# A change to a kernel

A Trainium2 kernel in raw Bass. Each change is traced through the code before it is run; then its result is given, and at the end why.

## The inputs

The reference program's inputs, by name, type and shape:

~~~text
x: float32 [2, 2048, 512]
cond_1024: float32 [2, 512]
L0_cond_Wx: float32 [512, 512]
L0_cond_Wh: float32 [512, 512]
L0_cond_b: float32 [512]
L0_ffn_w1: float32 [2048, 512]
L0_ffn_b1: float32 [2048]
L0_ffn_w2: float32 [512, 2048]
L0_ffn_b2: float32 [512]
~~~

## The kernel

This version passes the check below. Parts that the changes do not touch are left out, as marked.

~~~python
from contextlib import ExitStack
import concourse.bass as bass
from concourse import mybir
ALU = mybir.AluOpType
ACT = mybir.ActivationFunctionType
F32 = mybir.dt.float32
BF16 = mybir.dt.bfloat16
F16 = mybir.dt.float16
U16 = mybir.dt.uint16
I16 = mybir.dt.int16
I32 = mybir.dt.int32
AX_X = mybir.AxisListType.X
AX_XY = mybir.AxisListType.XY
AX_XYZ = mybir.AxisListType.XYZ
P = 128
BATCH, T, D, F = 2, 2048, 512, 2048
KT = D // P
FT = F // P
COLS = P
CHUNKS = COLS // BATCH
STEPS = T // CHUNKS
SEAM = COLS - BATCH
GUESS = 20
FIXED = 12
assert FIXED % 4 == 0 and STEPS % 2 == 0
F16_BOUND = 60000.0
LEFT_OUT = 2.0 ** -11
WH_SCALE = 256.0
SEAM_TOL = 2.0 ** -17
GTOK = 512
NTOK = BATCH * T
GROUPS = NTOK // GTOK
SLOTS_PER_GROUP = GTOK // COLS
FIRST_GROUP = (STEPS - GUESS) // SLOTS_PER_GROUP
assert FIRST_GROUP * SLOTS_PER_GROUP == STEPS - GUESS == FIXED
X_ORDER = tuple((i + FIRST_GROUP) % GROUPS for i in range(GROUPS))
HALF = GTOK // 2
SUM_BANK, CROSS_BANK = 2, 3
GUESS_FROM = 15
def chain_bank(i):
    return (i + 1) % 2
def guess_of(n):
    step = STEPS - GUESS + (n - GUESS_FROM) // 2
    return step if n >= GUESS_FROM and (n - GUESS_FROM) % 2 == 0 and step < STEPS else None
KEPT, SPILL = 4, 3
LAST = 4
HELD = (8, 9, 10, 11)
PLACE = {0: 0, 1: 1, 2: 2, 3: 3, 5: 0, 6: 1, 7: 2}
SPILLED = (5, 6, 7)
TURNS = (1, 5, 6, 7, 3, 0, 2, LAST)
TOKENS = (5, 3, 6, 4, 7, 0, 1, 2)
def tokens(g):
    return TOKENS[g]
STORED_AT = {1: 1, 5: 0, 6: 3, 7: 0, 3: 3, 0: 0, 2: 2}
Q_SLOT = {6: 5, 7: 4, 3: 0, 0: 1, 2: 2, LAST: 6}
AHEAD = 2
assert GROUPS == KEPT + SPILL + 1
QUARTERS = 4
PAIRS = FT // 2
LAST_TURN = GROUPS - 1
SECOND_UNCHECKED = 2
ORDER = (LAST, 3, 0, 1, 2, 5, 6, 7)
# ... lines 63 to 68 stand in the diff
SCALE_ROW_BANK, SCALE_BANK = 0, 1
ROW_BANK, COUNT_BANK = 7, 7
BESIDE_FIX = {4: (0, 3), 5: (3, 6), 6: (6, 9), 7: (9, 12), 8: (12, 15), 9: (15, 18),
              10: (18, 20), 11: (20, 23), 12: (23, 26)}
def holder_of(i):
    before = [e for e in range(i) if FIRST_BANK[e] == FIRST_BANK[i]]
    return before[-1] if before else None
def first_tile(i):
    return (i + 2) % FT
ACC_RING = 4
LATE = HELD[0]
SCALED_PAIRS = (GROUPS - 1) * PAIRS + LATE // 2
EPS = 1e-8
ROUND = 1.5 * 2.0 ** 23
ACT_MAX = 255.0
W_MIN, W_MAX = -128.0, 127.0
LOWEST = -1.0e30
BITS_UNIT = 2.0 ** -24
HQ_RING = 8
OWN = (0, 4, 8, 12)
Y_RING = KT
TOGETHER = 3
IDLE_START = 7
IDLE_HIDDEN = (4, 4)
IDLE_BANK = 7
SPARE_BANK, HIDDEN_BANK = 4, 5
SEAM_LINKS = 4
def rnn_ffn_program(nc, xT, h0T, wx, wh, bT, w1, b1T, w2, b2T, ident, yT):
    with ExitStack() as ctx:
        def sb(name, shape, dt):
            return ctx.enter_context(nc.sbuf_tensor(name, shape, dt))
        def sem(name):
            return ctx.enter_context(nc.semaphore(name))
        arena_words = (STEPS * KT * COLS + (1 + STEPS) * D + FT * GTOK
                       + HQ_RING * GTOK // 2 + GTOK)
        arena = sb("arena", [P, arena_words], F32)
        def part(at, words, dtype=F32):
            area = arena[:, at:at + words]
            return area if dtype == F32 else area.bitcast(dtype)
        xw_words = STEPS * KT * COLS
        xw_area = part(0, xw_words)
        xw = xw_area.rearrange("p (s k c) -> p s k c", s=STEPS, k=KT)
        q_words = GROUPS * KT * GTOK // 2
        q_ints = part(0, q_words, U16).rearrange("p (g k t) -> p g k t", g=GROUPS, k=KT)
        q = part(0, q_words, F16).rearrange("p (g k t) -> p g k t", g=GROUPS, k=KT)
        states_flat = part(xw_words, (1 + STEPS) * D)
        states = states_flat.rearrange("p (s k c) -> p s k c", k=KT, c=COLS)
        x_in = states_flat[:, D:D + KT * NTOK].rearrange("p (g k t) -> p g k t", g=GROUPS, k=KT)
        work = xw_words + (1 + STEPS) * D
        fixed_words = FIXED * KT * COLS
        fixed_flat = part(work, fixed_words)
        fixed = fixed_flat.rearrange("p (s k c) -> p s k c", k=KT, c=COLS)
        wx_sb = part(work, 2048).rearrange("p (k n) -> p k n", k=KT)
        w_in = part(work + 2048, 4096).rearrange("p (a n) -> p a n", a=2)
        assert fixed_words == 2048 + 4096
        after_fixed = work + fixed_words
        wh_sb = part(after_fixed, 2048).rearrange("p (k n) -> p k n", k=KT)
        wh_high = part(after_fixed + 2048, 1024, F16).rearrange("p (k n) -> p k n", k=KT)
        guess = part(after_fixed + 3072, 512, F16).rearrange("p (a k c) -> p a k c", a=2, k=KT)
        error = guess
        idle_in = part(after_fixed + 3584, GTOK // 2, BF16)
        seam_diff = part(after_fixed + 3584, 512).rearrange("p (k c) -> p k c", k=KT)
        error_first = part(after_fixed + 3584, GTOK // 2, F16).rearrange("p (k c) -> p k c", k=KT)
        def error_of(t):
            return error_first if t == 0 else error[:, t % 2]
        keep_words = FT * GTOK
        keep_at = xw_words + D - keep_words
        assert keep_at + KEPT * keep_words == work + keep_words
        keep_flat = part(keep_at, KEPT * keep_words)
        keep = keep_flat.rearrange("p (g f t) -> p g f t", g=KEPT, f=FT)
        rings = work + keep_words
        hidden = part(rings, HQ_RING * GTOK // 2, U16).rearrange("p (r t) -> p r t", r=HQ_RING)
        hq = part(rings, HQ_RING * GTOK // 2, F16).rearrange("p (r t) -> p r t", r=HQ_RING)
        q_second_ints = part(rings, KT * GTOK // 2, U16).rearrange("p (k t) -> p k t", k=KT)
        q_second = part(rings, KT * GTOK // 2, F16).rearrange("p (k t) -> p k t", k=KT)
        first_at = xw_words + D
        assert first_at == keep_at + STORED_AT[TURNS[0]] * keep_words
        q_first_ints = part(first_at, KT * GTOK // 2, U16).rearrange("p (k t) -> p k t", k=KT)
        q_first = part(first_at, KT * GTOK // 2, F16).rearrange("p (k t) -> p k t", k=KT)
        u_own = part(rings + HQ_RING * GTOK // 2, GTOK, I16).rearrange(
# ... lines 149 to 158 stand in the diff
                  + [keep_at + 3 * keep_words + n * quarter_words for n in range(QUARTERS)]
                  + [keep_at + n * quarter_words for n in range(QUARTERS)]
                  + [keep_at + keep_words + n * quarter_words for n in range(2)])
        def fetched_pair(g, f):
            at = places[SPILLED.index(g) * QUARTERS + f // QUARTERS] + f % QUARTERS * GTOK
            return part(at, 2 * GTOK).rearrange("p (e t) -> p e t", e=2)
        def kept_at(g, f):
            if g in SPILLED:
                return places[SPILLED.index(g) * QUARTERS + f // QUARTERS] + f % QUARTERS * GTOK
            return keep_at + g * keep_words + f * GTOK
        def whole_half(g, c):
            at = kept_at(g, c * HALF_F)
            assert kept_at(g, c * HALF_F + QUARTERS) == at + quarter_words
            return part(at, HALF_F * GTOK, F16).rearrange("p (a w e z) -> p a w e z", w=2, e=2, z=GTOK)
        def whole_ints(g, pair):
            return part(kept_at(g, 2 * pair), GTOK, U16).rearrange("p (e t) -> p e t", e=2)
        def whole_part(g, c, t):
            return whole_half(g, c)[:, :, 0, :, t * HALF:(t + 1) * HALF]
        def whole_sum(g, m):
            held = whole_half(g, (m - 1) // 2)[:, :, 1, (m - 1) % 2, :]
            return held.rearrange("p a (e u) -> p a e u", e=2)
        y_scaled = part((last_tiles + KT) * GTOK, GTOK)
        assert (last_tiles + KT + 1) * GTOK <= keep_at
        assert Q_SLOT[LAST] * KT * GTOK // 2 >= last_tiles * GTOK
        w1_words = sb("w1_words", [P, KT * F // 2], F32)
        w1t = w1_words[:, :].bitcast(F16).rearrange("p (k f) -> p k f", k=KT)
        wx_sums = w1_words[:, 0:4 * 2 * HALF].rearrange("p (i k n) -> p i k n", i=4, k=2)
        w2t = sb("w2t", [P, FT, D], F16)
        w1_ints = w2t
        x_done = x_in[:, X_ORDER[2]:X_ORDER[2] + 2]
        assert X_ORDER[3] == X_ORDER[2] + 1
        w2_ints = x_done.bitcast(F16).rearrange("p g k t -> p (g k t)").rearrange(
            "p (i f) -> p i f", i=KT)
        w2_words = HALF_F * HALF // 2
        assert 4 * w2_words == KT * F // 2
        def w2_part(c, r):
            return w2t[:, c * HALF_F:(c + 1) * HALF_F, r * HALF:(r + 1) * HALF]
        def w2_sum(m):
            area = w1_words[:, m * w2_words:(m + 1) * w2_words].bitcast(F16)
            return area.rearrange("p (f n) -> p f n", f=HALF_F)
        def last_at(f):
            return f if f < HELD[0] else f - len(HELD)
        def last_pair(f):
            return last_keep[:, last_at(f):last_at(f) + 2, :]
        spill = nc.dram_tensor("spill", (SPILL, P, keep_words), F32, kind="Internal").ap()
        id32 = sb("id32", [P, P], F32)
        ones = sb("ones", [1, P], F32)
        b_sb = sb("b_sb", [P, KT], F32)
        b1_sb = sb("b1_sb", [P, FT], F32)
        b2_sb = sb("b2_sb", [P, KT], F32)
        w1_absmax = sb("w1_absmax", [P, FT], F32)
        w1_scale = sb("w1_scale", [P, FT], F32)
        w1_inv = sb("w1_inv", [P, FT], F32)
        w2_absmax = sb("w2_absmax", [P, KT], F32)
        w2_scale = sb("w2_scale", [P, KT], F32)
        w2_inv = sb("w2_inv", [P, KT], F32)
        slot_max = sb("slot_max", [P, 2 + STEPS], F32)
        seam_max = sb("seam_max", [P, 3], F32)
        wh_max = sb("wh_max", [P, 1], F32)
        error_max = sb("error_max", [P, 1], F32)
        stat = sb("stat", [P, 1], F32)
        stat_row = sb("stat_row", [1, 1], F32)
        seam_over = sb("seam_over", [P, 4], F32)
        guess_row = sb("guess_row", [1, 1], F32)
        ones_col = sb("ones_col", [P, 1], F32)
        redo_flag = sb("redo_flag", [1, 1], I32)
        s_in = sb("s_in", [P, 1], F32)
        s_in_inv = sb("s_in_inv", [P, 1], F32)
        hid_max = sb("hid_max", [P, 1], F32)
        s_hid = sb("s_hid", [P, 1], F32)
        s_hid_inv = sb("s_hid_inv", [P, 1], F32)
        s1 = sb("s1", [P, FT], F32)
        s1_inv = sb("s1_inv", [P, FT], F32)
        s1_bits = sb("s1_bits", [P, FT], F32)
        late_max = sb("late_max", [P, FT - LATE], F32)
        hid_parts = sb("hid_parts", [P, SCALED_PAIRS + FT - LATE], F32)
        bq1 = sb("bq1", [P, FT], F32)
        t1 = sb("t1", [P, FT], F32)
        scale1 = sb("scale1", [P, FT], F32)
        bias1 = sb("bias1", [P, FT], F32)
# ... lines 239 to 250 left out
        x_landed = [sem(f"x_landed{i}") for i in range(2)]
        w_landed = [sem(f"w_landed{i}") for i in range(2)]
        w_in_free = sem("w_in_free")
        idle_set = sem("idle_set")
        ones_set = sem("ones_set")
        wh_link = sem("wh_link")
        wh_split = sem("wh_split")
        w_link = sem("w_link")
        w1_turned = sem("w1_turned")
        w2_turned = sem("w2_turned")
        xw_acc = sem("xw_acc")
        xw_kept = sem("xw_kept")
        x_sums_ready = sem("x_sums_ready")
        wx_sums_ready = sem("wx_sums_ready")
        product = {n: sem(f"product{n}") for n in range(1, 8)}
        kept_p1 = sem("kept_p1")
        kept_p16 = sem("kept_p16")
        kept_p167 = sem("kept_p167")
        kept_10 = sem("kept_10")
        added_00 = sem("added_00")
        added_01 = sem("added_01")
        added_11 = sem("added_11")
        bits_set = sem("bits_set")
        guess_laid = sem("guess_laid")
        guess_z = sem("guess_z")
        guess_ready = sem("guess_ready")
        z_ready = sem("z_ready")
        sum_ready = sem("sum_ready")
        state_ready = sem("state_ready")
        fix_bits_set = sem("fix_bits_set")
        fixed_laid = sem("fixed_laid")
        fixed_z = sem("fixed_z")
        fixed_ready = sem("fixed_ready")
        error_ready = sem("error_ready")
        error_link = sem("error_link")
        fixed_copied = sem("fixed_copied")
        seams_moved = sem("seams_moved")
        stat_link = sem("stat_link")
        stat_ready = sem("stat_ready")
        stat_turned = sem("stat_turned")
        row_ready = sem("row_ready")
        stat_spread = sem("stat_spread")
        seams_judged = sem("seams_judged")
        seams_counted = sem("seams_counted")
        row_known = sem("row_known")
        row_spread = sem("row_spread")
        again_link = sem("again_link")
        q_again = sem("q_again")
        second_again = sem("second_again")
        scales_again = sem("scales_again")
        made_again = sem("made_again")
        kept_again = sem("kept_again")
        flag_ready = sem("flag_ready")
        flag_seen = sem("flag_seen")
        repair_begun = sem("repair_begun")
        sc_link = sem("sc_link")
        first_kept = sem("first_kept")
        q_ready = sem("q_ready")
        acc_ready = sem("acc_ready")
        half_ready = sem("half_ready")
        acc_seen = sem("acc_seen")
        acc_kept = sem("acc_kept")
        spare_kept = sem("spare_kept")
        kept_seen = sem("kept_seen")
        spilled = [sem(f"spilled{n}") for n in range(QUARTERS)]
        fetched = [sem(f"fetched{n}") for n in range(QUARTERS)]
        hid_ready = sem("hid_ready")
        hid_spread = sem("hid_spread")
        sums_scale_ready = sem("sums_scale_ready")
        scales1_ready = sem("scales1_ready")
        scales2_ready = sem("scales2_ready")
        relu_ready = sem("relu_ready")
        own_rounded = sem("own_rounded")
        own_ready = sem("own_ready")
        whole_made = sem("whole_made")
        whole_sums = sem("whole_sums")
        w2_sums = sem("w2_sums")
        quarter_made = sem("quarter_made")
        quarter_taken = sem("quarter_taken")
        hq_used = sem("hq_used")
# ... lines 331 to 337 stand in the diff
        xT_v = xT.rearrange("(k p) (g t) -> g p k t", p=P, t=GTOK)
        yT_v = yT.rearrange("(k p) (g t) -> g k p t", p=P, t=GTOK)
# ... lines 340 to 345 stand in the diff
            with engine.If(flag != 0):
                with engine.Fori(1, CHUNKS) as r:
                    again = load_flag(engine)
                    with engine.If(again != 0):
                        repair(r)
                then()
        def wx_part(c, r):
            return wx_sb[:, 2 * c:2 * c + 2, r * HALF:(r + 1) * HALF]
        def x_part(i, c, t):
            return x_in[:, X_ORDER[i], 2 * c:2 * c + 2, t * HALF:(t + 1) * HALF]
        def x_sum(i, n):
            if n == 3:
                return x_part(i, 0, 1)
            if i < GROUPS - 2:
                free = xw_area[:, X_ORDER[GROUPS - 2 + i % 2] * KT * GTOK:][:, 0:KT * GTOK]
            else:
                free = x_in[:, X_ORDER[i - (GROUPS - 2)]].rearrange("p k t -> p (k t)")
            at = (1, 2, 4).index(n) * 2 * HALF
            return free[:, at:at + 2 * HALF].rearrange("p (k t) -> p k t", k=2)
        def xw_part(i, r, t):
            first = X_ORDER[i] * SLOTS_PER_GROUP + t * (SLOTS_PER_GROUP // 2)
            return xw[:, first:first + SLOTS_PER_GROUP // 2, 2 * r:2 * r + 2, :]
        block = ctx.enter_context(nc.Block())
        @block.sync
        def _(sp):
            wx_v = wx.rearrange("(k p) n -> k p n", p=P)
            for k in range(KT):
                nc.sync.dma_start(wx_sb[:, k, :], wx_v[k]).then_inc(wx_in[k], 16)
            nc.sync.dma_start(b_sb[:, :], bT).then_inc(small_in, 16)
            nc.sync.dma_start(id32[:, :], ident).then_inc(small_in, 16)
            def load_x(i, par, first=False):
                if not first:
                    sp.wait_ge(x_landed[par], (i - 2) * 8 if par == 0 else (i - 1) * 8)
                nc.sync.dma_start(x_in[:, X_ORDER[i]], xT_v[X_ORDER[i]]).then_inc(x_landed[par], 16)
            def load_w(g, par, piece):
                sp.wait_ge(w_in_free, g + 1)
                nc.sync.dma_start(*piece).then_inc(w_landed[par], 16)
            def w1_piece(i, par):
                return w_in[:, par, :].rearrange("p (a d) -> p a d", a=4), w1_v[i]
            load_x(1, 1, first=True)
            load_w(0, 0, w1_piece(0, 0))
            load_x(2, 0, first=True)
            nc.sync.dma_start(wh_sb[:, :, :], wh.rearrange("(k p) n -> p k n", p=P)).then_inc(wh_in, 16)
            load_w(1, 1, w1_piece(1, 1))
            load_x(3, 1)
            load_x(4, 0)
            load_w(2, 0, w1_piece(2, 0))
            load_x(5, 1)
            load_w(3, 1, w1_piece(3, 1))
            load_x(6, 0)
            load_w(4, 0, (w_in[:, 0, :], w2_v[0]))
            load_x(7, 1)
            for i in range(5, GROUPS):
                load_w(i, i % 2, (w_in[:, i % 2, :], w2_v[i - 4]))
            sp.wait_ge(product[3], GROUPS - 1)
            sp.wait_ge(w_in_free, 2 + KT)
            for n in range(FT):
                nc.sync.dma_start_transpose(w1t[:, :, n * P:(n + 1) * P],
                                            w1_ints[:, n, :]).then_inc(w1_turned, 16)
            sp.wait_ge(w1_turned, 16 * FT)
            sp.wait_ge(w_in_free, 2 + 2 * KT)
            for i in range(KT):
                nc.sync.dma_start_transpose(w2t[:, :, i * P:(i + 1) * P],
                                            w2_ints[:, i, :]).then_inc(w2_turned, 16)
            piece = keep_words // QUARTERS
            per = PAIRS // QUARTERS
            for s, g in enumerate(SPILLED):
                for n in range(QUARTERS):
                    sp.wait_ge(acc_kept, ACC_RING + TURNS.index(g) * PAIRS + (n + 1) * per)
                    if s > 0:
                        sp.wait_ge(spilled[n], 16 * s)
# ... lines 417 to 422 stand in the diff
                    sp.wait_ge(relu_ready, PAIRS - len(OWN))
                    sp.wait_ge(own_ready, len(OWN))
                elif k < 2 + QUARTERS:
# ... lines 426 to 432 stand in the diff
                nc.sync.dma_start(part(places[k], quarter_words),
                                  spill[s, :, n * piece:(n + 1) * piece]).then_inc(fetched[n], 16)
            def store(n):
                for d in range(KT):
# ... lines 437 to 460 stand in the diff
        def _(pool):
            nc.gpsimd.dma_start(states[:, 0, :, 0:BATCH], h0T).then_inc(h0_in, 16)
            nc.gpsimd.dma_start(b1_sb[:, :], b1T).then_inc(b12_in, 16)
            nc.gpsimd.dma_start(b2_sb[:, :], b2T).then_inc(b12_in, 16)
            nc.gpsimd.memset(ones[:, :], 1.0).then_inc(ones_set, 1)
            nc.gpsimd.memset(ones_col[:, :], 1.0).then_inc(ones_set, 1)
            def x_sums(i):
                pool.wait_ge(x_landed[i % 2], i * 8 + 8 * (i % 2))
                if i == GROUPS - 2:
                    pool.wait_ge(xw_acc, KT)
                elif i > 2:
                    pool.wait_ge(product[4], i - 2)
                if i == GROUPS - 1:
                    pool.wait_ge(product[3], 1)
                done = 4 * (i - 1)
                nc.gpsimd.tensor_tensor(x_sum(i, 1), x_part(i, 0, 1), x_part(i, 0, 0),
                                        ALU.subtract).then_inc(x_sums_ready, 1)
                pool.wait_ge(x_sums_ready, done + 1)
                nc.gpsimd.tensor_tensor(x_sum(i, 3), x_part(i, 1, 1), x_part(i, 0, 1),
                                        ALU.subtract).then_inc(x_sums_ready, 1)
                nc.gpsimd.tensor_tensor(x_sum(i, 2), x_part(i, 1, 1), x_sum(i, 1),
                                        ALU.subtract).then_inc(x_sums_ready, 1)
                pool.wait_ge(x_sums_ready, done + 3)
                nc.gpsimd.tensor_tensor(x_sum(i, 4), x_part(i, 1, 0), x_sum(i, 2),
                                        ALU.subtract).then_inc(x_sums_ready, 1)
            for i in range(1, GROUPS):
                x_sums(i)
# ... lines 488 to 494 stand in the diff
        def _(pe):
            pe.sem_inc(acc_kept, ACC_RING)
            pe.sem_inc(hq_used, HQ_RING)
            pe.sem_inc(y_ready, Y_RING)
            pe.sem_inc(y_half, 1)
            def idle_products(n, at, weights, source):
                for _ in range(n):
                    nc.tensor.matmul(bank[:, at, :], weights, source, start=True, stop=True)
            pe.wait_ge(idle_set, 1)
            idle_products(IDLE_START, 7, idle_in[:, 0:P], idle_in)
            def half_product(n, at, weights, x_half, first=False):
                for k in range(2):
                    for j in range(2):
                        mm = nc.tensor.matmul(bank[:, at, j * HALF:(j + 1) * HALF],
                                              weights[:, k, j * P:(j + 1) * P], x_half[:, k, :],
                                              start=(first and j == 0 and k == 0), stop=(k == 1),
                                              skip_group_check=True)
                    if k == 0 and n == GUESS_FROM:
                        for at_guess in range(4, 8):
                            idle = nc.tensor.matmul(bank[:, at_guess, 0:2 * COLS], idle_in[:, 0:P],
                                                    idle_in[:, 0:2 * COLS], start=True, stop=True)
                        idle.then_inc(bits_set, 1)
                    elif k == 0 and guess_of(n) is not None:
                        if guess_of(n) == STEPS - GUESS + 1:
                            pe.wait_ge(wh_split, 1)
                        guess_step(guess_of(n))
                return mm
            def guess_bank(s, j):
                return bank[:, 4 + 2 * (s % 2) + j // 2, (j % 2) * COLS:(j % 2) * COLS + SEAM]
            def guess_step(s):
                n = s - (STEPS - GUESS)
                pe.wait_ge(guess_laid, n)
                for j in range(KT):
                    for k in range(KT):
                        if j == 0 and k % 2 == 0:
                            pe.wait_ge(guess_ready, 2 * (n - 1) + k // 2 + 1)
                        mm = nc.tensor.matmul(guess_bank(s, j), wh_high[:, k, j * P:(j + 1) * P],
                                              guess[:, (n - 1) % 2, k, 0:SEAM], start=False,
                                              stop=(k == KT - 1), skip_group_check=True)
                    if j % 2 == 1:
                        mm.then_inc(guess_z, 1)
            def products(n, at, state):
                for k in range(2):
                    pe.wait_ge(state_ready, n * KT + k + 1)
                    for j in range(KT):
                        nc.tensor.matmul(bank[:, at + j, 0:COLS], wh_sb[:, k, j * P:(j + 1) * P],
                                         state(k), start=(k == 0), stop=False)
                for j in range(KT):
                    for k in range(2, KT):
                        if j == 0:
                            pe.wait_ge(state_ready, n * KT + k + 1)
                        mm = nc.tensor.matmul(bank[:, at + j, 0:COLS],
                                              wh_sb[:, k, j * P:(j + 1) * P], state(k),
                                              start=False, stop=(k == KT - 1))
                    mm.then_inc(z_ready, 1)
            def main_pass(first):
                with pe.Fori(0, STEPS // 2) as half:
                    s = half * 2
                    for par in range(2):
                        if par == 1:
                            pe.wait_ge(kept_10, 2 * (GROUPS - 1))
                            pe.wait_ge(added_01, GROUPS - 1)
                        products(first + s + par, 4 - 4 * par, lambda k: states[:, s + par, k, :])
            def fix_step(t):
                def add(j, k):
                    at = 4 + 2 * (t % 2) + j // 2
                    first = (j % 2) * COLS
                    return nc.tensor.matmul(bank[:, at, first + BATCH:first + COLS],
                                            wh_high[:, k, j * P:(j + 1) * P],
                                            error_of(t - 1)[:, k, 0:SEAM], start=False,
                                            stop=(k == KT - 1), skip_group_check=True)
                pe.wait_ge(fixed_laid, t)
                pe.wait_ge(error_ready, 2 * t - 1)
                for j, k in ((0, 0), (1, 0), (0, 1), (1, 1), (2, 0), (3, 0)):
                    add(j, k)
                pe.wait_ge(error_ready, 2 * t)
                for j, k in ((0, 2), (0, 3), (1, 2), (1, 3)):
                    mm = add(j, k)
                mm.then_inc(fixed_z, 1)
                for j, k in ((2, 1), (2, 2), (2, 3), (3, 1), (3, 2), (3, 3)):
# ... lines 575 to 819 left out
            def quarter_product(at, weights, hidden_quarter, first=False):
# ... lines 821 to 827 left out
                mm.then_inc(quarter_made, 1)
            def products_by_quarters(i):
                g = ORDER[BY_QUARTERS[i]]
# ... lines 831 to 834 left out
                elif i > 1:
                    pe.wait_ge(y_ready, Y_RING + (BY_QUARTERS[i - 2] + 1) * KT)
# ... lines 837 to 852 left out
            for n in range(GROUPS):
                if n in BY_QUARTERS:
                    products_by_quarters(BY_QUARTERS.index(n))
                else:
                    second_products(PLAIN.index(n))
        @block.scalar
        def _(act):
            x0_v = xTk_v[X_ORDER[0]]
# ... lines 861 to 1058 left out
            for turn, g in enumerate(TURNS[:-1]):
# ... lines 1060 to 1062 left out
                staged = [s for s, h in enumerate(SPILLED)
                          if STORED_AT[h] == at and TURNS.index(h) < turn]
# ... lines 1065 to 1068 left out
                for pair in range(PAIRS):
# ... lines 1070 to 1072 left out
                    if staged and pair % (PAIRS // QUARTERS) == 0:
                        act.wait_ge(spilled[pair * QUARTERS // PAIRS], (staged[-1] + 1) * 16)
# ... lines 1075 to 1089 left out
            def ring_pair(i, f):
                g = ORDER[PLAIN[i]]
                if g in SPILLED:
                    act.wait_ge(fetched[f // QUARTERS], (SPILLED.index(g) + 1) * 16)
# ... lines 1094 to 1104 left out
            def whole_pairs(i, first, end):
                g = ORDER[BY_QUARTERS[i]]
                for pair in range(first, end):
                    if g in SPILLED:
                        act.wait_ge(fetched[2 * pair // QUARTERS], (SPILLED.index(g) + 1) * 16)
# ... lines 1110 to 1134 left out
            for i in range(2, len(BY_QUARTERS)):
                whole_pairs(i, 0, PAIRS)
        @block.vector
        def _(dve):
# ... lines 1139 to 1340 left out
            def group_states(g):
                at = tokens(g) * (KT * GTOK)
                if tokens(g) < FIRST_GROUP:
# ... lines 1344 to 1499 left out
            def output(i, tiles, last=False):
                n = PLAIN[i]
                for d in tiles:
                    dve.wait_ge(xb_ready, n * KT + d + 1)
                    if d == KT - 1 and not last:
                        dve.wait_ge(y_half, 1 + i + 1)
                        nc.vector.tensor_tensor(xb(n)[:, d], y_scaled[:, :], xb(n)[:, d],
# ... lines 1507 to 1512 left out
                    nc.vector.scalar_tensor_tensor(
                        out=xb(n)[:, d], in0=bank[:, 4 + d, :], scalar=s2_bits[:, d:d + 1],
                        in1=xb(n)[:, d], op0=ALU.mult, op1=ALU.add).then_inc(y_ready, 1)
            def ring_pair(i, f):
                g = ORDER[PLAIN[i]]
                if g in SPILLED:
                    dve.wait_ge(fetched[f // QUARTERS], (SPILLED.index(g) + 1) * 16)
# ... lines 1520 to 1543 left out
            def sum_1(i):
                g = ORDER[BY_QUARTERS[i]]
                dve.wait_ge(whole_made, i * PAIRS + PAIRS // 2)
                difference(g, 1, whole_part(g, 0, 1), whole_part(g, 0, 0))
            def sum_2(i):
                g = ORDER[BY_QUARTERS[i]]
# ... lines 1550 to 1552 left out
            def sum_3(i):
                g = ORDER[BY_QUARTERS[i]]
                difference(g, 3, whole_part(g, 1, 1), whole_part(g, 0, 1))
            def sum_4(i):
                g = ORDER[BY_QUARTERS[i]]
                dve.wait_ge(whole_sums, 4 * i + 2)
                difference(g, 4, whole_part(g, 1, 0), whole_sum(g, 2))
            def take(i, made, r, t, at, done):
                n = BY_QUARTERS[i]
                dve.wait_ge(quarter_made, 7 * i + made)
                if made > 1:
                    dve.wait_ge(quarter_taken, TAKEN * i + min(made - 1, TAKEN))
                for j in range(2):
                    d = 2 * r + j
                    dve.wait_ge(xb_ready, n * KT + d + 1)
                    block = xb(n)[:, d, t * HALF:(t + 1) * HALF]
# ... lines 1569 to 1600 left out
            for i in range(len(BY_QUARTERS)):
                chain_at, plain_at, other_at = QUARTER_BANKS[i % 2]
                more = i + 1 < len(BY_QUARTERS)
# ... lines 1604 to 1646 left out
~~~

## The check

Each version is built for the chip and then run in the instruction-level simulator with its race detector on. The run must end, and the outputs must be finite and agree with the reference within bounds. A version can fail by a data race, a semaphore race, a deadlock, NaN or inf, wrong values, a read of memory that it has not written, or a refusal by the build. The simulator fills memory that was never written with NaN and refuses most reads of bytes that still belong to an earlier tile.

## Change 1, to the kernel above

~~~diff
--- before.py
+++ after.py
@@ -63,6 +63,7 @@
 BY_QUARTERS = (2, 3, 4, 5, 6, 7)
 PLAIN = (0, 1)
 HALF_F = FT // 2
+FIRST_OWN = 5
 QUARTER_BANKS = ((0, 1, 2), (4, 5, 6))
 TAKEN = 5
 FIRST_BANK = (0, 1, 2, 3, 0, 1, 6, 4, 5, 2, 3, 0, 1, 6, 4, 5)
@@ -149,10 +150,11 @@
             "p (r t) -> p r t", r=2)
         last_tiles = FT - len(HELD)
         last_keep = part(0, last_tiles * GTOK).rearrange("p (f t) -> p f t", f=last_tiles)
-        xb_pair = [part(at, KT * GTOK).rearrange("p (k t) -> p k t", k=KT)
-                   for at in (last_tiles * GTOK, 0)]
+        slot_1, slot_2 = keep_at + keep_words, keep_at + 2 * keep_words
+        xb_at = ([last_tiles * GTOK, 0, last_tiles * GTOK, 0, last_tiles * GTOK]
+                 + [slot_1 + 2 * KT * GTOK, slot_1 + 3 * KT * GTOK, slot_2])
         def xb(n):
-            return xb_pair[n % 2]
+            return part(xb_at[n], KT * GTOK).rearrange("p (k t) -> p k t", k=KT)
         quarter_words = keep_words // QUARTERS
         assert KT * GTOK == quarter_words and last_tiles * GTOK == 3 * quarter_words
         places = ([quarter_words, 2 * quarter_words]
@@ -331,7 +333,8 @@
         y_acc = sem("y_acc")
         y_half = sem("y_half")
         y_ready = sem("y_ready")
-        xb_landed = [[sem(f"xb_landed{n}_{k}") for k in range(KT)] for n in range(2)]
+        xb_landed = [[sem(f"xb_landed{n}_{k}") for k in range(KT)]
+                     for n in range(2 + GROUPS - FIRST_OWN)]
         xb_begun = sem("xb_begun")
         xb_ready = sem("xb_ready")
         y_stored = [sem(f"y_stored{k}") for k in range(KT)]
@@ -340,6 +343,8 @@
         xTk_v = xT.rearrange("(k p) (g t) -> g k p t", p=P, t=GTOK)
         w1_v = w1.rearrange("(i a p) d -> i p a d", a=4, p=P)
         w2_v = w2.rearrange("(i p) f -> i p f", p=P)
+        def landed_of(n):
+            return xb_landed[n % 2 if n < FIRST_OWN else 2 + n - FIRST_OWN]
         def load_flag(engine):
             return engine.value_load(redo_flag[:, :], min_val=0, max_val=P)
         def while_flagged(engine, flag, repair, then):
@@ -417,6 +422,8 @@
                     at = STORED_AT[g] * keep_words + n * piece
                     nc.sync.dma_start(spill[s, :, n * piece:(n + 1) * piece],
                                       keep_flat[:, at:at + piece]).then_inc(spilled[n], 16)
+            def quarters_to(g):
+                return BY_QUARTERS.index(ORDER.index(g)) + 1
             def fetch(k):
                 s, n = k // QUARTERS, k % QUARTERS
                 if k < 2:
@@ -426,7 +433,7 @@
                     sp.wait_ge(relu_ready, 2 * (PAIRS - len(OWN)))
                     sp.wait_ge(own_ready, 2 * len(OWN))
                 else:
-                    sp.wait_ge(quarter_made, 7 if k < 2 + 2 * QUARTERS else 14)
+                    sp.wait_ge(quarter_made, 7 * quarters_to(0 if k < 2 + 2 * QUARTERS else 1))
                 sp.wait_ge(spilled[n], 16 * SPILL)
                 if s > 0:
                     sp.wait_ge(fetched[n], 16 * s)
@@ -437,24 +444,43 @@
                     sp.wait_ge(y_ready, Y_RING + n * KT + d + 1)
                     nc.sync.dma_start(yT_v[tokens(ORDER[n]), d], xb(n)[:, d]).then_inc(y_stored[d], 16)
             def load_again(n):
+                if n >= FIRST_OWN:
+                    sp.wait_ge(quarter_made, 7 * (quarters_to(1) if n < GROUPS - 1 else quarters_to(2)))
                 for d in range(KT):
-                    if n > 1:
+                    if 1 < n < FIRST_OWN:
                         sp.wait_ge(y_stored[d], (n - 1) * 16)
-                    nc.sync.dma_start(xb(n)[:, d], xTk_v[tokens(ORDER[n]), d]).then_inc(xb_landed[n % 2][d], 16)
+                    nc.sync.dma_start(xb(n)[:, d], xTk_v[tokens(ORDER[n]), d]).then_inc(landed_of(n)[d], 16)
             sp.wait_ge(acc_ready, GROUPS * PAIRS)
             load_again(0)
             sp.wait_ge(relu_ready, 1)
             sp.wait_ge(own_ready, 1)
             load_again(1)
-            fetches = {0: (2, 3), 1: (4, 5), 2: (6, 7), 3: (8,), 4: (9, 10), 5: (11,)}
             fetch(0)
             fetch(1)
-            for n in range(GROUPS):
-                store(n)
-                if n + 2 < GROUPS:
-                    load_again(n + 2)
-                for k in fetches.get(n, ()):
-                    fetch(k)
+            store(0)
+            load_again(2)
+            fetch(2)
+            fetch(3)
+            store(1)
+            load_again(3)
+            fetch(4)
+            fetch(5)
+            store(2)
+            load_again(4)
+            fetch(6)
+            fetch(7)
+            store(3)
+            load_again(5)
+            fetch(8)
+            fetch(9)
+            load_again(6)
+            store(4)
+            fetch(10)
+            fetch(11)
+            load_again(7)
+            store(5)
+            store(6)
+            store(7)
             for d in range(KT):
                 sp.wait_ge(y_stored[d], 16 * GROUPS)
         @block.gpsimd
@@ -488,7 +514,7 @@
             pool.wait_ge(scales2_ready, 1)
             for n in range(GROUPS):
                 for d in range(KT):
-                    pool.wait_ge(xb_landed[n % 2][d], n // 2 * 16 + 16)
+                    pool.wait_ge(landed_of(n)[d], n // 2 * 16 + 16 if n < FIRST_OWN else 16)
                     nc.gpsimd.tensor_scalar(xb(n)[:, d], xb(n)[:, d], bq2[:, d:d + 1], None,
                                             ALU.add).then_inc(xb_ready, 1)
         @block.tensor
~~~

### Trace

1. Diff, hunk by hunk.
 - Adds `FIRST_OWN = 5`.
 - Replaces `xb_pair` with `xb_at` (eight arena offsets); `xb(n)` builds a `[P, 4, 512]` view at `xb_at[n]`.
 - Enlarges `xb_landed` from 2 rows to 2 + 8 - 5 = 5 rows of 4 semaphores.
 - Adds `landed_of(n)`.
 - Adds `quarters_to(g)` on the sync queue; `fetch` computes its `quarter_made` threshold from it.
 - `load_again(n)` for n >= 5 waits on `quarter_made` instead of `y_stored`, and increments `landed_of(n)`.
 - The loop of stores, loads and fetches is written out in a new order.
 - The Pool wait uses `landed_of(n)` with 16 for n >= 5.

2. Offsets in words. `xw_words` = 32·4·128 = 16384 and `keep_words` = 16·512 = 8192. `keep_at` = 16384 + 512 - 8192 = 8704. Slots 0 to 3 start at 8704, 16896, 25088 and 33280; a quarter is 2048. `last_tiles` = 12, so `last_keep` is 0..6144. `xb_at` gives 6144, 0, 6144, 0, 6144 for n = 0..4, the places the old parity gave. Then n = 5 is at 16896 + 4096 = 20992, n = 6 at 23040 (ending at 25088), and n = 7 at 25088..27136. `y_scaled` at 8192..8704 touches none of them. All lie inside the arena, so it does not grow.

3. Do the new buffers overlap a fetched quarter? `places` is 2048, 4096, the four quarters of slot 3, the four of slot 0, then 16896 and 18944. The last ends at 20992, exactly where xb(5) starts. Group 5 uses places 0..3, group 6 uses 4..7 and group 7 uses 8..11. None enters 20992..27136, so the spaces are disjoint.

4. Who holds 20992..27136 beforehand? `kept_at(g, f)` puts group 1 in slot 1 and group 2 in slot 2. xb(5) and xb(6) cover group 1's tiles 8 to 15, and xb(7) covers group 2's tiles 0 to 3. With ORDER = (4, 3, 0, 1, 2, 5, 6, 7), group 1 is at position 3, index 1 of `BY_QUARTERS`; group 2 is at position 4, index 2. So `quarters_to(1)` = 2 and the threshold is 14; `quarters_to(2)` = 3 and it is 21. For n = 5 and 6, `n < GROUPS - 1` selects 14; n = 7 selects 21. The indices match the owners.

5. Does `quarter_made` >= 14 cover every reader? `take` waits `7 * i + made`, so each group makes seven products and the fourteenth is group 1's last. `mm.then_inc(quarter_made, 1)` sits on the matmul, and the Trainium skill's tensor-engine page says matmuls start and complete in program order, so all earlier PE reads are over. The vector-engine sums that read `whole_part(g, ...)` and write `whole_sum` feed these products. The PE lines that wait for `whole_sums` are among those left out. The unchanged fetches into slot 1's first half use the same threshold 14, and the products consume both halves of the group together. No printed reader of group 1 comes after its products. For slot 2 the same reasoning holds at 21.

6. Do older DMAs still touch these bytes? Spills read slots `STORED_AT` 0, 3, 0 for groups 5, 6 and 7, not slots 1 or 2. `q_first` starts at 16896 with 4·512/2 = 1024 words, ending at 17920, below xb(5). The q area ends at 8192. Nothing there conflicts.

7. Fetch thresholds. k = 6..9 gives `quarters_to(0)`: ORDER.index(0) = 2, index 0, so 7. k = 10 and 11 give 14. These equal the old 7 and 14. Fetch 9 and fetch 11 move earlier in the queue, but place 9 is in slot 0 (guard 7) and place 11 in slot 1 (guard 14). `fetched[n]` is still required at `16 * s`: fetch(8) waits for `fetched[0]` at 32, met by fetches 0 and 4. A consumer waiting for 32 therefore cannot be satisfied in part by fetch(8).

8. Landing semaphores. For n < 5 parity 0 carries n = 0, 2, 4, with waits 16, 32, 48; parity 1 carries n = 1, 3, with 16, 32. `n // 2 * 16 + 16` gives those. load_again(2) comes after store(0), whose `y_ready` follows `xb_ready`, hence after the Pool saw 16. For n = 5, 6, 7 the rows are 2, 3, 4, each incremented once, and the Pool waits for 16. Rows 0..4 exist. This matters because the DMA page warns against in-flight transfers sharing one semaphore; the three loads that can now run ahead have their own.

9. Are the dropped `y_stored` waits needed? load_again(5) formerly waited for 64 because xb(5) overwrote xb(3). Now nothing printed loads into offset 0 after n = 3, or 6144 after n = 4. load_again(4) still waits for 48, with stores 0, 1, 2 issued and store(3) not yet. The final wait is `16 * GROUPS` = 128, which only all eight stores can reach. The reuse that each old wait guarded has gone.

10. Can the new sync order block? Queue: store(3), load 5 (needs 14), fetch 8, 9, load 6 (14), store(4), fetch 10, 11, load 7 (21), stores 5, 6, 7. Store(3) waits for `y_ready` 4 + 12 + d + 1, group 1's output, which needs xb(3), loaded after store(1). Products up to 14 need nothing behind that point. Store(4) needs xb(4) and group 2, both supplied earlier. Group 5, possibly prepared during position 4, has fetches 0..3 before store(2). Group 6 has fetches 4..7 before store(3). Group 7 has 8..11 before store(5). Loads 5, 6, 7 all precede store(5). Every wait has its producer ahead.

11. Remaining uses. `output` and `take` name `xb(n)`, so Pool, vector engine and stores see the same bytes. xb is still a part of the arena and keeps its shape and F32 type, so the GpSimd add stays SBUF to SBUF. Printed semaphores come to about 123 after the twelve added; the few left-out declarations leave the total below the 256 on the core, of which some are reserved. Whether a left-out line still names `xb_pair` is not visible.

12. Weighing: no fault follows from the printed lines. The riskiest new access is the load of xb(5) and xb(6) into group 1's second half. It is closed by `sp.wait_ge(quarter_made, 7 * (quarters_to(1) ...))` at 14; xb(7) is closed by 21. The residual risk is an unseen late user of slots 1 or 2. The forecast is a pass.

Verdict before the run: it passes the check (chance of passing: 87 in 100).

### Result

The version passed the check. It also gave the right result on a Trainium2 chip.

## Why change 1 passed

A near version failed with a semaphore race:

~~~text
SemaphoreRace: SP (I-258) increments semaphore 209:xb_landed0_0 from 48 to 64 and is not ordered after Pool (I-407)'s wait for it >= 48, which can be met by SP (I-221) (incremented it to 48) and also by this update: on hardware the wait may pass after either.
~~~

From that version to this one:

~~~diff
--- before.py
+++ after.py
@@ -334,5 +334,6 @@
         y_half = sem("y_half")
         y_ready = sem("y_ready")
-        xb_landed = [[sem(f"xb_landed{n}_{k}") for k in range(KT)] for n in range(2)]
+        xb_landed = [[sem(f"xb_landed{n}_{k}") for k in range(KT)]
+                     for n in range(2 + GROUPS - FIRST_OWN)]
         xb_begun = sem("xb_begun")
         xb_ready = sem("xb_ready")
@@ -343,4 +344,6 @@
         w1_v = w1.rearrange("(i a p) d -> i p a d", a=4, p=P)
         w2_v = w2.rearrange("(i p) f -> i p f", p=P)
+        def landed_of(n):
+            return xb_landed[n % 2 if n < FIRST_OWN else 2 + n - FIRST_OWN]
         def load_flag(engine):
             return engine.value_load(redo_flag[:, :], min_val=0, max_val=P)
@@ -447,5 +450,5 @@
                     if 1 < n < FIRST_OWN:
                         sp.wait_ge(y_stored[d], (n - 1) * 16)
-                    nc.sync.dma_start(xb(n)[:, d], xTk_v[tokens(ORDER[n]), d]).then_inc(xb_landed[n % 2][d], 16)
+                    nc.sync.dma_start(xb(n)[:, d], xTk_v[tokens(ORDER[n]), d]).then_inc(landed_of(n)[d], 16)
             sp.wait_ge(acc_ready, GROUPS * PAIRS)
             load_again(0)
@@ -512,5 +515,5 @@
             for n in range(GROUPS):
                 for d in range(KT):
-                    pool.wait_ge(xb_landed[n % 2][d], n // 2 * 16 + 16)
+                    pool.wait_ge(landed_of(n)[d], n // 2 * 16 + 16 if n < FIRST_OWN else 16)
                     nc.gpsimd.tensor_scalar(xb(n)[:, d], xb(n)[:, d], bq2[:, d:d + 1], None,
                                             ALU.add).then_inc(xb_ready, 1)
~~~

The riskiest place is the landing count of the loads that no longer wait for an earlier store. For n >= 5 `load_again` waits only on `quarter_made`; `if 1 < n < FIRST_OWN:` skips `y_stored`. That store wait used to keep a load behind Pool's earlier wait: store(n - 2) needs `y_ready`, whose writer needs `xb_ready`, which Pool gives after its wait.

The near version kept `xb_landed[n % 2][d]`. With d = 0 and parity 0, loads 0, 2, 4, 6 bring it to 16, 32, 48, 64. The queue issues load 6 before `store(4)`, so nothing orders its increment after Pool's wait for 48, meant for load 4, or after load 4's own increment, which that wait counts. The message says this: I-258 increments 48 to 64, unordered after I-407's wait, which I-221 can meet.

The rule comes from the message; the DMA page gives the chip's reason: two DMAs in flight on one semaphore can fill the count before the earlier one has landed.

Here `landed_of(n)` gives n = 5, 6, 7 rows 2, 3, 4, each raised once to 16 and awaited at 16. Rows 0 and 1 serve n < 5, where `y_stored` still orders the loads.

The buffers are guarded apart from this: group 1's bytes by `quarter_made` 14, group 2's by 21.

The trace in hindsight. Step 8 decided it: "the three loads that can now run ahead have their own" is what the near version lacked. Step 5 claims the products cover every reader of groups 1 and 2, but rests partly on left-out PE lines; the pass settles that for the simulator, and the chip run gave the right result. Step 11's semaphore total also relies on left-out declarations, and its doubt over a surviving `xb_pair` is settled by the build.

To carry over. When a DMA load drops the wait that kept it behind a consumer's wait on a shared landing semaphore, check whether its increment can meet that earlier wait ahead of the increments the wait counts, and whether it now has a semaphore of its own.
